# A change to a kernel

A Trainium2 kernel in raw Bass. Each change is traced through the code before it is run; then its result is given, and at the end why.

## The inputs

The reference program's inputs, by name, type and shape:

~~~text
L0_attn_hidden_states: float32 [1, 2048, 512]
L0_attn_w_in: float32 [1284, 512]
L0_attn_conv_w: float32 [768, 4]
L0_attn_conv_b: float32 [768]
L0_attn_A_log: float32 [4]
L0_attn_D: float32 [4]
L0_attn_dt_bias: float32 [4]
L0_attn_w_out: float32 [512, 512]
L0_attn_ln1_w: float32 [512]
L0_attn_ln2_w: float32 [512]
L0_attn_gate_w: float32 [1792, 512]
L0_attn_up_w: float32 [1792, 512]
L0_attn_down_w: float32 [512, 1792]
L0_ffn_qweight: int32 [512, 512]
L0_ffn_scales: float32 [512, 8]
L0_ffn_zeros: float32 [512, 8]
L0_ffn_lora_A: float32 [16, 512]
L0_ffn_lora_B: float32 [512, 16]
L0_ffn_bias: float32 [512]
~~~

## The kernel

This version passes the check below. Parts that the changes do not touch are left out, as marked.

~~~python
import itertools
from contextlib import ExitStack
import concourse.bass as bass
from concourse import mybir
ALU = mybir.AluOpType
ACT = mybir.ActivationFunctionType
F32 = mybir.dt.float32
F16 = mybir.dt.float16
BF16 = mybir.dt.bfloat16
I32 = mybir.dt.int32
AX_X = mybir.AxisListType.X
P = 128
# ... lines 13 to 24 left out
def build(nc, x_in, w_in_t, conv_w, conv_b, a_log, d_skip, dt_bias, w_out_t, ln1_w, ln2_w,
          gate_t, up_t, down_t, q_t, scales_t, zeros_t, lora_a, lora_b_t, bias, out):
    T, DM = x_in.shape
# ... lines 28 to 35 left out
    INTER = gate_t.shape[1]
# ... lines 37 to 39 left out
    CH = ST // P
    NCH = T // P
    PAIR = 2 * P
    NP = INTER // PAIR
    NC = 4
# ... lines 45 to 47 left out
    with ctx:
# ... lines 49 to 57 left out
        xs = sb("xs", [P, NCH, DM])
# ... lines 59 to 88 left out
        S = sb("S", [P, 2, H, P])
# ... lines 90 to 126 left out
        cT = [cT_all[:, 1024 * s:1024 * (s + 1)].rearrange("p (a k t) -> p a k t", a=2, k=KB) for s in range(NC)]
        o_t = [x_t[:, s, :] for s in range(NC)]
# ... lines 129 to 170 left out
        d_d = sb("d_d", [P, 3])
# ... lines 172 to 189 left out
        PS = ctx.enter_context(nc.psum_tensor("PS", [P, 8, 512], F32))
# ... lines 191 to 200 left out
        EARLY_GU = 4
# ... lines 202 to 207 left out
        def bank(b):
            return PS[:, b, :]
        def heads(b):
            return PS[:, b, :].rearrange("p (h q) -> p h q", h=H)
        def chunk_of(t, c):
            return t[:, bass.ds(c, 1), :].rearrange("p o n -> p (o n)")
        def tokens_of(t, c):
            return t[:, :, :, bass.ds(c * P, P)]
# ... lines 216 to 218 left out
        s_o = [sem(f"s_o{k}") for k in range(NC)]
        s_n0T = sem("s_n0T"); s_hT = sem("s_hT"); s_h1 = [sem(f"s_h1{c}") for c in range(CH)]; s_h2T = sem("s_h2T")
        s_acc = [sem(f"s_acc{k}") for k in range(3)]
        s_cT = [sem(f"s_cT{k}") for k in range(NC)]
# ... lines 223 to 244 left out
        e_T, e_thi, e_tlo, e_norm, e_sadd, e_add, e_dn, e_ev, e_p1, = (
            sem(n) for n in "e_T e_thi e_tlo e_norm e_sadd e_add e_dn e_ev e_p1 ".split())
        e_gated_lo, e_down, e_acc, e_w_gu0, e_w_gu1d, e_w_hi, e_fold, e_mk = (
            sem(n) for n in "e_gated_lo e_down e_acc e_w_gu0 e_w_gu1d e_w_hi e_fold e_mk".split())
        e_scx, e_wscale, e_dsx, e_descale, e_c_var, e_c_rstd, e_c_scale = (
            sem(n) for n in "e_scx e_wscale e_dsx e_descale e_c_var e_c_rstd e_c_scale".split())
# ... lines 251 to 255 left out
        def put(key, done, b=None):
            b = next(turn) if b is None else b
            PLAN[key] = b, freed[b]
            freed[b] = done
# ... lines 260 to 263 left out
            if q in (1, 3, 5, 7):
                put(("f", CH + q // 2), (e_x1, CH + q // 2 + 1))
        for c in range(NCH):
            i, j = divmod(c, CH)
            if c + 2 * CH < NCH:
                put(("f", c + 2 * CH), (e_x1, c + 2 * CH + 1))
            if c == 2 * CH + 2:
                put(("mx", 0), (e_wscale, 1))
            if i + 1 < NS:
                put_proj(i + 1, SLOTS[j][0])
            else:
                put(("gu", j, 0), (e_gated, j + 1), B_P[0])
                put(("gu", j, 1), (e_gated, j + 1), B_P[1])
            put(("w", c), (e_x2, c + 1), None if i + 1 < NS else B_P[2])
            if i + 1 < NS:
                for q in SLOTS[j][1:]:
                    put_proj(i + 1, q)
        PLAN["mx", 1] = B_TB, (e_xB_T, NCH)
        def gu_bank(p, n, g):
            return PLAN["gu", n, g][0] if p == 0 and n < EARLY_GU else 2 * (n % 2) + g
        NU = (NP - 1) * 4
        UNITS = [(p, x, u) for p in range(1, NP)
                 for x, u in (((0, 0), (1, 0), (0, 1), (1, 1)) if p == 1 else ((0, 0), (0, 1), (1, 0), (1, 1)))]
        IP1, IP2, IP6, IP7, IP5, IP3, IP4 = range(7)
        FREE_AT = (2, 1, 2, 3, 5, 6, 7)
# ... lines 289 to 300 stand in the diff
        def tile_lo(p, i):
            if p == 0:
                return e_gated_lo, max(ORDERS[0].index(k) for k in (i, NS + i)) + 1
            return e_gated_lo, 2 * NS + 2 * max(m for m in range(NU) if UNITS[m][0] == p and UNITS[m][2] == i // 2) + i % 2 + 1
        def tile_down(p, i):
            if (p, i * CH) in DOWNS:
                return e_dn, DOWNS.index((p, i * CH + CH - 1)) + 1
            return e_down, (i + 1) * CH
        def added(d):
            return s_acc[d % 3], 16 * (d // 3 + 1)
        def d_bank(d):
            return 5 + d % 2
        B_MX = 7
        def p_bank(m, idx):
            return bank((7 * m + idx) % N_P)
        def h2_part(a, k, i):
            return h2[:, a, k, i * ST:(i + 1) * ST]
        block = ctx.enter_context(nc.Block())
        @block.sync
        def _(sp_):
            def load_x(c, j):
                sp_.dma_start(x_t[:, j, :], x_in[bass.ds(c * P, P), :]).then_inc(s_x[j], 16)
            q_v = q_t.rearrange("(k p) n -> p k n", p=P)
            w_in_v = w_in_t.rearrange("(k p) n -> p k n", p=P)
            for k in range(KB):
# ... lines 326 to 338 left out
            def load_pair(p):
                cols = bass.ds(p * PAIR, PAIR)
# ... lines 341 to 343 left out
            def across(dst, src, done):
                out_ = dst.rearrange("p a k t -> p (a k) t")
                sp_.dma_start_transpose(out_, src.rearrange("p a n -> p (a n)")).then_inc(done, 16)
# ... lines 347 to 385 left out
            for p in range(2, NP):
                sp_.wait_ge(e_w_gu1d, p * 2)
                load_pair(p)
            def c_t(c):
                sp_.wait_ge(e_cn_lo, c + 1)
                if c >= NC:
                    sp_.wait_ge(e_cffn, c - NC + 1)
                across(cT[c % NC], c_np[c % NC], s_cT[c % NC])
            for c in range(NC):
                c_t(c)
            for c in range(NCH):
                if c + NC < NCH:
                    c_t(c + NC)
                sp_.wait_ge(e_out, c + 1)
                sp_.dma_start(out[bass.ds(c * P, P), :], o_t[c % NC]).then_inc(s_o[c % NC], 16)
            for k in range(NC):
                sp_.wait_ge(s_o[k], 16 * (NCH // NC))
        @block.gpsimd
        def _(po):
# ... lines 405 to 418 left out
            def xb(c, j):
                po.wait_ge(e_n0_hi, c + 1)
                po.tensor_tensor(x_t[:, j, :], x_t[:, j, :], hb[:, :], ALU.add).then_inc(e_x_bias, 1)
# ... lines 422 to 432 left out
            def scan_d(c, j):
                po.wait_ge(e_S, c + 1)
                po.tensor_tensor(S[:, j % 2, :, :], S[:, j % 2, :, :], d_diag[:, :, :], ALU.add).then_inc(e_SD, 1)
            def rms2(c, j):
                po.wait_ge(e_ssq, c + 1)
                po.tensor_scalar(ms[:, c:c + 1], ssq[:, c:c + 1], DOWN / DM, EPS * DOWN, ALU.mult, ALU.add).then_inc(e_ms, 1)
# ... lines 439 to 441 left out
                po.tensor_tensor(chunk_of(xs, c), chunk_of(xs, c), x2[:, j % 2, :], ALU.add).then_inc(e_xres, 1)
# ... lines 443 to 522 left out
            def t_ready(q, r_):
                if q > 0:
                    po.wait_ge(e_tlo, 4 * (q - 1) + r_ + 1)
            def t_op(q, n):
# ... lines 527 to 539 left out
                elif n == 1:
                    t_ready(q, T3)
                    chain(po.tensor_tensor(t3, b12[1], b11[1], ALU.subtract))
                elif n == 2:
                    po.tensor_tensor(t1, t1, t3, ALU.add).then_inc(e_T, 1)
                elif n == 3:
# ... lines 546 to 548 left out
                elif n == 4:
                    t_ready(q, T2)
                    chain(po.tensor_tensor(t2_, b22[1], b12[1], ALU.subtract))
                elif n == 5:
                    po.tensor_tensor(t3, t3, t2_, ALU.add).then_inc(e_T, 1)
                elif n == 6:
                    po.wait_ge(e_T, 4 * q + 2)
                    chain(po.tensor_tensor(t2_, b22[0], t1, ALU.subtract))
                elif n == 7:
                    po.tensor_tensor(t2_, t2_, b22[1], ALU.add).then_inc(e_T, 1)
                elif n == 8:
# ... lines 560 to 564 left out
            def s_adds(p):
# ... lines 566 to 571 left out
                po.tensor_tensor(s_tmp[0], a21, a22, ALU.add).then_inc(e_sadd, 1)
# ... lines 573 to 577 left out
            def x_add(d):
# ... lines 579 to 581 left out
                elif (p - 1, c) in DOWNS:
                    po.wait_ge(*added(DOWNS.index((p - 1, c))))
                else:
                    po.wait_ge(e_acc, c + 1)
                po.wait_ge(e_ev, d + 1)
                po.dma_start(chunk_of(xs, c), d_tmps[d % 3], accum_op=ALU.add).then_inc(s_acc[d % 3], 16)
# ... lines 588 to 596 left out
            def unit(m):
                p, n = UNITS[m][0], m % 4
                ds = downs_of(m)
                for d in ds:
                    x_add(d)
                if p + 1 < NP and n == 2:
                    s_adds(p + 1)
            for m in range(NU):
# ... lines 605 to 610 left out
            def c_bias(c):
                po.wait_ge(e_cn_hi, c + 1)
                po.tensor_tensor(chunk_of(xs, c), chunk_of(xs, c), hb[:, :], ALU.add).then_inc(e_c_bias, 1)
            for c in range(NC):
                c_norm(c, c % NC)
            for c in range(NCH):
                c_bias(c)
                if c + NC < NCH:
                    c_norm(c + NC, c % NC)
        @block.scalar
        def _(ac):
            def hi0(c, j):
# ... lines 623 to 627 left out
                elif c > CH:
# ... lines 629 to 632 left out
            def tc0(c):
# ... lines 634 to 636 left out
                ac.activation(nT32[c % 2].rearrange("p k t -> p (k t)"), bank(B_TA), ACT.Copy).then_inc(e_n0T, 1)
            def hi1(c, j):
# ... lines 639 to 641 left out
                elif c == CH:
                    ac.wait_ge(s_h1[CH - 1], 16)
                elif c == CH - 1:
# ... lines 645 to 647 left out
                for dst in (hn_of(c), hn_parts(c)[:, 0, :]):
                    last = ac.activation(dst, chunk_of(xs, c), ACT.Identity, scale=r1[:, c, 1:2], bias=b1[:, c, 1:2])
# ... lines 650 to 655 left out
            def renorm(c):
                if c > 0:
                    ac.wait_ge(e_x2, c)
                ac.activation(n1[:, :], chunk_of(xs, c), ACT.Identity, scale=r1[:, c, 0:1], bias=b1[:, c, 0:1]).then_inc(e_n1, 1)
# ... lines 660 to 692 left out
            def cut_a():
                ac.wait_ge(e_wscale, 1)
                hi_gu(0).then_inc(e_w_hi, 1)
            def conv(i, b):
                w = b % 2
                src = bank(PLAN["proj", i, b][0])
# ... lines 699 to 714 left out
            def tanh_z(i, h):
# ... lines 716 to 718 left out
                ac.activation(th[:, 1, :], bank(PLAN["proj", i, CB + h][0]), ACT.Tanh, scale=d_ih[:, :]).then_inc(e_tanh_z, 1)
# ... lines 720 to 724 left out
                    conv(i, q)
                else:
                    tanh_z(i, q - CB)
            def slot_b(i, q):
                if q < CB:
                    tanh(i, q)
            def w_in_hi(piece):
                for k in range(KB):
                    last = ac.activation(w_in[0][:, k, piece], raw_in[:, k, piece], ACT.Copy, scale=lsw[:, k:k + 1])
                last.then_inc(e_whi, 1)
            def step(c):
                i, j = divmod(c, CH)
                a = c + 2 * CH
                if c > 0:
                    i_late, late = (c - 1) // CH + 1, SLOTS[(c - 1) % CH][1:]
                if c + 1 < NCH:
                    scan_ecs(c + 1, (c + 1) % CH)
                    scan1(c + 1, (c + 1) % CH)
                if c > 0 and i_late < NS:
                    for q in late[1:]:
                        slot_a(i_late, q)
                    slot_b(i_late, late[0])
                if a + 1 < NCH:
                    hi0(a + 1, (a + 1) % CH)
                if c > 0 and i_late < NS:
                    for q in late[1:]:
# ... lines 751 to 756 stand in the diff
                    hi1(a, a % CH)
                if c + 1 < NCH:
                    scan2(c + 1, (c + 1) % CH)
                renorm(c)
                if i + 1 < NS:
                    slot_a(i + 1, SLOTS[j][0])
                    slot_b(i + 1, SLOTS[j][0])
                    if j == 0:
                        sp_exp(i + 1)
                else:
                    gate(0, j)
                square(c, j)
                if i + 1 < NS:
                    slot_a(i + 1, SLOTS[j][1])
                if c == 2 * CH + 2:
                    cut_a()
# ... lines 773 to 779 stand in the diff
                for k in range(KB):
                    ac.activation(w_ffn[0][:, k, :], wf[:, k, :], ACT.Copy, scale=sw[:, 0:1]).then_inc(e_fhi, 1)
                ac.wait_ge(e_small, 1)
                conv(0, 0)
                hi0(5, 1)
                conv(0, 1)
                w_in_hi(W_IN_PIECES[2])
                sp_exp(0)
                tanh(0, 0)
                conv(0, 2)
                tanh(0, 1)
                hi1(4, 0)
                hi0(6, 2)
                conv(0, 3)
                tanh(0, 2)
                conv(0, 4)
                tanh(0, 3)
                hi1(5, 1)
                hi0(7, 3)
                conv(0, 5)
                tanh(0, 4)
                tanh_z(0, 0)
                tanh(0, 5)
                hi1(6, 2)
                hi0(8, 0)
# ... lines 805 to 849 left out
            def norm(p, part):
                if part == 0:
                    ac.wait_ge(e_wscale, p + 1)
# ... lines 853 to 890 left out
            def t_hi(q, r_):
                u, k = T_BLOCKS[q]
                if q == 0 and r_ == 0:
                    ac.wait_ge(e_proj, NS * NPL)
                    ac.wait_ge(e_dt_mm, NS)
                if q == 2 and r_ == 0:
                    ac.wait_ge(e_wo, NCH)
                ac.wait_ge(e_T, 4 * q + r_ + 1)
                ac.activation(t_of[u][0][:, r_, k, :], t_tmp[r_], ACT.Copy).then_inc(e_thi, 1)
# ... lines 900 to 907 left out
            def hi_s(m, ab):
# ... lines 909 to 913 left out
                elif x == 0:
# ... lines 915 to 919 left out
                ac.wait_ge(e_gu, 2 * NS + 7 * m + IP1 + 1)
                if m == 0:
                    ac.wait_ge(s_h2T, NCH * 16)
                else:
                    ac.wait_ge(e_add, 7 * (m - 1) + 2)
                ac.activation(p1s, p_bank(m, IP1), ACT.Copy).then_inc(e_p1, 1)
            def evict(d):
                p = DOWNS[d][0]
                ac.wait_ge(e_dn, d + 1)
                if d >= 3:
                    ac.wait_ge(*added(d - 3))
                else:
                    ac.wait_ge(e_xres, NCH)
                ac.activation(d_tmps[d % 3], bank(d_bank(d)), ACT.Copy, scale=d_d[:, p % 3:p % 3 + 1]).then_inc(e_ev, 1)
            def gate(p, n):
                k = order_of(p)[n]
                if n == 0:
                    ac.wait_ge(e_xbc, NS * CB)
                    ac.wait_ge(e_sz, NS * ZB)
                ac.wait_ge(e_gu, n + 1)
                ac.wait_ge(e_descale, 1)
                ac.activation(gt[:, n % 2, :], bank(gu_bank(p, n, 0)), ACT.Tanh, scale=dgh[:, 0:1]).then_inc(e_tanh_g, 1)
                ac.wait_ge(e_gated, n + 1)
                ac.activation(m_of(p, k // NS)[:, 0, k % NS, :], gp[:, n % 2, :], ACT.Copy).then_inc(e_gated_hi, 1)
            prologue()
# ... lines 945 to 952 stand in the diff
                        t_hi(2, r_)
                gate(0, n)
# ... lines 955 to 960 stand in the diff
                        st_a(1, part)
            for part in range(3):
                st_b(1, part)
            def weight_work(p, n, part):
                if n == 0 and p > 1:
                    st_b(p, part)
                elif p + 1 < NP:
                    if n == 2:
                        norm(p + 1, part)
                    if n == 3:
                        st_a(p + 1, part)
            def unit(m):
                p, n = UNITS[m][0], m % 4
                ds = downs_of(m)
                if m > 0:
                    hi_s(m - 1, 0)
# ... lines 977 to 987 stand in the diff
                weight_work(p, n, 1 if n == 2 else 2)
                if len(ds) > 2:
# ... lines 990 to 998 stand in the diff
            hi_s(NU - 1, 0)
            hi_s(NU - 1, 1)
            def c_hi(c, k):
                if c == 0:
                    ac.wait_ge(*added(max(d for d in range(N_D) if d % 3 == 2)))
                ac.wait_ge(e_c_scale, c + 1)
                if c >= NC:
                    ac.wait_ge(s_cT[k], (c // NC) * 16)
                for dst in (c_n[k], c_np[k][:, 0, :]):
                    last = ac.activation(dst, chunk_of(xs, c), ACT.Identity, scale=rC[:, c:c + 1], bias=bC[:, c:c + 1])
                last.then_inc(e_cn_hi, 1)
            for c in range(NCH):
                c_hi(c, c % NC)
        @block.vector
        def _(ve):
            n_self = [0]
            def chain(ins):
                n_self[0] += 1
                ins.then_inc(e_dve, 1)
                ve.wait_ge(e_dve, n_self[0])
            def link(ins, s, count):
                ins.then_inc(s, 1)
                ve.wait_ge(s, count)
            ve.memset(junk[:, :], 0.0).then_inc(e_zero, 1)
            ve.memset(sc[:, :], 0.0).then_inc(e_wzero, 1)
# ... lines 1024 to 1033 left out
            def stats(src, mv, stat, e_link, base, e_ve):
                link(ve.bn_stats(stat, src), e_link, base + 1)
                link(ve.bn_aggr(mv[:, 0:2], stat), e_link, base + 2)
                if mv.shape[-1] > 3:
                    ve.tensor_scalar(mv[:, 2:3], mv[:, 1:2], EPS, None, ALU.add)
                    ve.tensor_scalar(mv[:, 3:4], mv[:, 1:2], (1.0 + EPS) * DOWN, EPS * EPS * DOWN, ALU.mult, ALU.add).then_inc(e_ve, 1)
                else:
                    ve.tensor_scalar(mv[:, 2:3], mv[:, 1:2], EPS, DOWN, ALU.add, ALU.mult).then_inc(e_ve, 1)
# ... lines 1042 to 1048 left out
            def ffn_weight(k):
# ... lines 1050 to 1052 left out
                chain(ve.scalar_tensor_tensor(wf[:, k, :], bank(s_), LORA_SCALE, q_raw[:, k, :], ALU.mult, ALU.mult))
                ve.scalar_tensor_tensor(wf[:, k, :], bank(z), LORA_SCALE, wf[:, k, :], ALU.mult, ALU.add).then_inc(e_wf, 1)
# ... lines 1055 to 1114 left out
            def x1_stats(c, j, b):
                ve.wait_ge(e_ffn, c + 1)
                ve.wait_ge(e_x_bias, c + 1)
                link(ve.scalar_tensor_tensor(chunk_of(xs, c), bank(b), 0.5 / ACT_SCALE if c < CH else d_f[:, :], x_t[:, j, :], ALU.mult, ALU.add),
                     e_x1, c + 1)
                stats(chunk_of(xs, c), mv1[:, c, :], st6[:, 1, :], e_x1_bn, c * 2, e_x1_var)
            def cut_decay(i, k):
# ... lines 1122 to 1127 left out
                elif k == 1:
                    ve.wait_ge(e_cs_cut, base + 1)
                    ve.tensor_tensor(cs_r[0:3 * NT, :], rows[0:3 * NT], cs_b[0:3 * NT, :], ALU.subtract).then_inc(e_cs_cut, 1)
                elif k == 2:
# ... lines 1132 to 1157 left out
            def advance(c, j):
# ... lines 1159 to 1161 left out
                for h in range(H):
                    last = ve.scalar_tensor_tensor(state[:, h, :], state[:, h, :], ecs[:, s, h, P - 1:P], heads(B_SS)[:, h, :],
                                                   ALU.mult, ALU.add)
                last.then_inc(e_state, 1)
            def residual2(c, j):
# ... lines 1167 to 1170 left out
                ve.tensor_tensor(x2[:, j % 2, :], n1[:, :], bank(PLAN["w", c][0]), ALU.add).then_inc(e_x2, 1)
            def taps(i, b, beside=None):
# ... lines 1173 to 1175 left out
                for k in range(NTAP - 1):
                    if k > 0:
                        ve.wait_ge(e_tapx, base + k)
                    ins = ve.scalar_tensor_tensor(xbc[i % 2][:, b, :], pre[:, w, k:k + ST], cw[:, b, k:k + 1], xbc[i % 2][:, b, :],
                                                  ALU.mult, ALU.add)
# ... lines 1181 to 1183 left out
            def silu(i, b):
                ve.wait_ge(e_tanh, i * CB + (b + 1))
                ve.scalar_tensor_tensor(xbc[i % 2][:, b, :], th[:, 0, :], 1.0, xbc[i % 2][:, b, :], ALU.add, ALU.mult).then_inc(e_xbc, 1)
            def silu_z(i, h):
                ve.wait_ge(e_tanh_z, i * ZB + (h + 1))
                ve.scalar_tensor_tensor(szs[i % 2][:, h, :], th[:, 1, :], 1.0, bank(PLAN["proj", i, CB + h][0]), ALU.add, ALU.mult).then_inc(e_sz, 1)
            def fold():
                ve.wait_ge(s_raw, 48)
                lnb = ln2[:, :].unsqueeze(2).broadcast_to([P, KB, PAIR])
                for g in range(2):
                    link(ve.tensor_tensor(raw_gu[:, g, :, :], raw_gu[:, g, :, :], lnb, ALU.mult), e_fold, g + 1)
# ... lines 1195 to 1209 left out
            def mx_bank(p):
                return PLAN["mx", p][0] if p < 2 else B_MX
# ... lines 1212 to 1215 left out
            def scales(p):
                n = [0]
                def lk(ins):
                    n[0] += 1
                    link(ins, e_scx, p * 5 + n[0])
                ve.wait_ge(e_all, 2 + p + 1)
                lk(ve.tensor_copy(mxa3[:, :], PS[:, mx_bank(p), P:P + 3]))
                power_of_two(pw3[:, :], sw3[:, :], mxa3[:, :], lk)
                assert n[0] == 5
                if p > 0:
                    l3 = lsw3[:, :].rearrange("p (g k) -> p g k", g=2)
                    chain(ve.tensor_tensor(l3, sw3[:, 0:2].unsqueeze(2).broadcast_to([P, 2, KB]), ln2[:, :].unsqueeze(1).broadcast_to([P, 2, KB]), ALU.mult))
                ve.sem_inc(e_wscale, 1)
# ... lines 1229 to 1259 left out
            def t_lo(q, r_):
                u, k = T_BLOCKS[q]
                ve.wait_ge(e_thi, 4 * q + r_ + 1)
                ve.tensor_tensor(t_of[u][1][:, r_, k, :], t_tmp[r_], t_of[u][0][:, r_, k, :], ALU.subtract).then_inc(e_tlo, 1)
            def softplus(i, k):
# ... lines 1265 to 1270 left out
                if k == 0:
                    ve.wait_ge(e_dt_mm, i + 1)
                    ve.scalar_tensor_tensor(four(v), four(PS[:, B_TB, DT_AT:DT_AT + NT]), d_i[:, :], rep(dtb), ALU.mult, ALU.add).then_inc(e_spx, 1)
                elif k == 1:
                    ve.wait_ge(e_spx, base + 1)
                    ve.tensor_scalar(m, v, -1.0, None, ALU.mult).then_inc(e_spx, 1)
                elif k == 2:
                    ve.wait_ge(e_spx, base + 2)
                    ve.tensor_tensor(m, m, v, ALU.min).then_inc(e_sp_neg, 1)
                elif k == 3:
                    ve.wait_ge(e_sp_exp, i + 1)
                    ve.tensor_scalar(s1, u, 2.0, None, ALU.add).then_inc(e_spx, 1)
                elif k == 4:
                    ve.wait_ge(e_spx, base + 3)
                    ve.reciprocal(s2, s1).then_inc(e_spx, 1)
                elif k == 5:
                    ve.wait_ge(e_spx, base + 4)
                    ve.tensor_tensor(s1, u, s2, ALU.mult).then_inc(e_spx, 1)
                elif k == 6:
                    ve.wait_ge(e_spx, base + 5)
                    ve.tensor_tensor(s2, s1, s1, ALU.mult).then_inc(e_spx, 1)
                elif k == 7:
                    ve.wait_ge(e_spx, base + 6)
                    ve.tensor_scalar(q, s2, 1.0 / 15, None, ALU.mult).then_inc(e_spx, 1)
                elif k < 14:
                    ve.wait_ge(e_spx, base + (k - 1))
                    ve.scalar_tensor_tensor(q, q, 1.0 / (13 - 2 * (k - 8)), s2, ALU.add, ALU.mult).then_inc(e_spx, 1)
                elif k == 14:
                    ve.wait_ge(e_spx, base + 13)
                    ve.scalar_tensor_tensor(q, q, 1.0, s1, ALU.add, ALU.mult).then_inc(e_spx, 1)
                elif k == 15:
                    ve.tensor_scalar(v, v, 0.0, None, ALU.max).then_inc(e_spx, 1)
                elif k == 16:
                    ve.wait_ge(e_spx, base + 15)
                    ve.scalar_tensor_tensor(dt[:, i % 2, :], q, 2.0, v, ALU.mult, ALU.add).then_inc(e_spx, 1)
# ... lines 1306 to 1366 left out
            def step(c):
# ... lines 1368 to 1405 left out
                    cut_decay(i + 1, 2)
                    cut_decay(i + 1, 3)
                if c == 2 * CH:
                    fold()
                if c == 2 * CH + 1:
                    maxima_gu()
                    maximum_d()
                if c == 2 * CH + 2:
                    scales(0)
                    descale(0)
                if c == 2 * CH + 3:
                    cut_a()
                if i + 1 < NS:
                    slot_a(i + 1, SLOTS[j][0], {1: 9}.get(j))
                    if j == 0:
                        softplus(i + 1, 0)
                        softplus(i + 1, 1)
                        softplus(i + 1, 2)
                else:
                    if j == 0:
                        cut_b()
                    gate_up(0, j)
                residual2(c, j)
                if i + 1 < NS:
                    slot_b(i + 1, SLOTS[j][0])
# ... lines 1431 to 1439 stand in the diff
                    bounds(1)
                if c == 3 * CH + 3:
                    bound_row(1)
            prep0(0, 0)
            zero_rows()
            ffn_weight(0)
            prep0(1, 1)
            ffn_weight(1)
            prep0(2, 2)
            ffn_weight(2)
            ffn_weight(3)
            prep0(3, 3)
            ffn_max()
            x1_stats(0, 0, B_P[0])
            max_row(0)
            x1_stats(1, 1, B_P[1])
            lo1(0, 0)
            ffn_scale()
            x1_stats(2, 2, B_P[0])
            lo1(1, 1)
            w_in_bound()
            clear()
            x1_stats(3, 3, B_P[1])
            max_row(1)
            lo1(2, 2)
# ... lines 1465 to 1470 left out
            def descale(p):
                back = 2.0 ** -W_TOP / ACT_SCALE
                ve.tensor_scalar(dgh[:, p % 2:p % 2 + 1], pw3[:, 0:1], 0.5 * back, None, ALU.mult)
                link(ve.tensor_scalar(d_tmp[:, :], pw3[:, 0:1], pw3[:, 1:2], pw3[:, 2:3], ALU.mult, ALU.mult), e_dsx, p + 1)
                ve.tensor_scalar(d_d[:, p % 3:p % 3 + 1], d_tmp[:, :], 0.5 * back * back / GATED_SCALE * 2.0 ** -W_TOP, None, ALU.mult).then_inc(e_descale, 1)
            def gate_up(p, n):
                s = n
                w = n % 2
                if n == 0:
                    ve.wait_ge(e_hist, NS * CB)
                ve.wait_ge(e_tanh_g, s + 1)
                link(ve.scalar_tensor_tensor(gt[:, w, :], gt[:, w, :], 1.0, bank(gu_bank(p, n, 0)), ALU.add, ALU.mult), e_silu_g, s + 1)
                ve.scalar_tensor_tensor(gp[:, w, :], gt[:, w, :], GATED_SCALE, bank(gu_bank(p, n, 1)), ALU.mult, ALU.mult).then_inc(e_gated, 1)
            def gate_lo(p, n):
                k = order_of(p)[n]
                ve.wait_ge(e_gated_hi, n + 1)
                hi, lo_ = (m_of(p, k // NS)[:, a, k % NS, :] for a in range(2))
                ve.tensor_tensor(lo_, gp[:, n % 2, :], hi, ALU.subtract).then_inc(e_gated_lo, 1)
# ... lines 1489 to 1492 left out
            def down(i):
                for t in range(CH):
                    c = i * CH + t
                    ve.wait_ge(e_down, c + 1)
                    ve.scalar_tensor_tensor(xs[:, c, :], bank(4 + t), d_d[:, 0:1], xs[:, c, :], ALU.mult, ALU.add).then_inc(e_acc, 1)
            def finish_a(m):
                k = m % 2
                ve.wait_ge(e_add, 7 * m + 7)
                ve.scalar_tensor_tensor(u3[k], th_s[0], GATED_SCALE, u3[k], ALU.mult, ALU.mult).then_inc(e_gated, 1)
                ve.wait_ge(e_tanh_g, 2 * NS + 2 * m + 2)
                ve.scalar_tensor_tensor(th_s[1], th_s[1], 1.0, u4, ALU.add, ALU.mult).then_inc(e_silu_g, 1)
            def finish_b(m):
                k = m % 2
                ve.wait_ge(e_silu_g, 2 * NS + 2 * m + 2)
                ve.scalar_tensor_tensor(c22[k], th_s[1], GATED_SCALE, c22[k], ALU.mult, ALU.mult).then_inc(e_gated, 1)
            def lo_s(m, ab):
                p, x, u = UNITS[m]
                hi, lo_ = (m_of(p, x)[:, a, 2 * u + ab, :] for a in range(2))
                ve.wait_ge(e_gated_hi, 2 * NS + 2 * m + ab + 1)
                ve.tensor_tensor(lo_, (c22 if ab else u3)[m % 2], hi, ALU.subtract).then_inc(e_gated_lo, 1)
            def unit(m):
                p, n, k = UNITS[m][0], m % 4, m % 2
                base = 7 * m
                if m > 0:
                    finish_a(m - 1)
                    finish_b(m - 1)
                    lo_s(m - 1, 0)
                ve.wait_ge(e_p1, m + 1)
                ve.wait_ge(e_gu, 2 * NS + base + 2)
# ... lines 1522 to 1527 stand in the diff
                    scales(p + 1)
                    descale(p + 1)
                ve.wait_ge(e_tanh_g, 2 * NS + 2 * m + 1)
                ve.scalar_tensor_tensor(th_s[0], th_s[0], 1.0, c11, ALU.add, ALU.mult).then_inc(e_silu_g, 1)
                ve.wait_ge(e_gu, 2 * NS + base + 4)
                ve.wait_ge(e_add, base + 2)
                ve.tensor_tensor(u3[k], u2, p_bank(m, IP7), ALU.add).then_inc(e_add, 1)
                if n == 0:
                    st_b(p)
                if p + 1 < NP:
                    if n == 1:
                        bound_g(p + 1, 0)
                        bound_g(p + 1, 1)
# ... lines 1541 to 1564 stand in the diff
                stats(chunk_of(xs, c), mvC[:, c, :], st6[:, k % 2, :], e_c_bn, c * 2, e_c_var)
            def c_lo(c, k):
                ve.wait_ge(e_cn_hi, c + 1)
                lo(c_np[k], c_n[k]).then_inc(e_cn_lo, 1)
            def c_out(c, k):
                ve.wait_ge(e_cffn, c + 1)
                ve.wait_ge(e_c_bias, c + 1)
# ... lines 1572 to 1583 stand in the diff
            down(0)
            st_a(1)
            gate_up(0, EARLY_GU + 2)
            gate_lo(0, EARLY_GU + 2)
            down(1)
            for r_ in range(1, 4):
                t_lo(2, r_)
            gate_up(0, EARLY_GU + 3)
            gate_lo(0, EARLY_GU + 3)
            for m in range(NU):
                unit(m)
            finish_a(NU - 1)
# ... lines 1596 to 1606 stand in the diff
                    done += 1
                c_out(c, c % NC)
                if N_LEAD + c < NCH:
                    tail(N_LEAD + c)
        @block.tensor
        def _(pe):
            def product(out_, lhs, rhs, n_k, first=True, last=True):
                todo = [(k, a, b) for k in range(n_k) for a, b in PARTS]
                for n, (k, a, b) in enumerate(todo):
                    ins = pe.matmul(out_, lhs(a, b, k), rhs(a, b, k), start=first and n == 0, stop=last and n == len(todo) - 1)
                return ins
            def ffn_parts(k):
                s_, z = W_BANKS[k % 2]
                cols = slice(k * P, (k + 1) * P)
                if k >= 2:
                    pe.wait_ge(e_wf, k - 1)
                pe.matmul(bank(s_), sel_rows[:, cols], sc[:, :], start=True, stop=True)
                if k == 0:
                    pe.wait_ge(e_zs, 1)
                pe.matmul(bank(z), sel_rows[:, cols], w_rows[:, :], start=True, stop=True).then_inc(e_parts, 1)
            def f(c):
                b, freed = PLAN["f", c]
                if c == CH:
                    pe.wait_ge(e_flo, KB)
                pe.wait_ge(s_n0T, (c - CH + 1) * 16)
                pe.wait_ge(*freed)
                product(bank(b), lambda a, b, k: nT[c % 2][:, a, k, :], lambda a, b, k: w_ffn[b][:, k, :], KB).then_inc(e_ffn, 1)
            def proj(i, q):
# ... lines 1635 to 1647 left out
                product(bank(b), lambda a, b, k: w_in[b][:, k, at:at + P], lambda a, b, k: h2T[a][:, k, tokens], KB).then_inc(e_proj, 1)
# ... lines 1649 to 1722 left out
            def w(c):
# ... lines 1724 to 1729 left out
                for h in range(H):
                    last = pe.matmul(bank(b), y[:, h, (c % CH) * P:(c % CH + 1) * P], w_out[:, h, :], start=h == 0, stop=h == H - 1)
# ... lines 1732 to 1752 left out
            def bound_turn(p):
# ... lines 1754 to 1756 left out
                elif p == 2:
                    pe.wait_ge(e_acc, 2 * CH)
                else:
                    pe.wait_ge(e_wscale, p)
                b = PLAN["mx", p][0] if p < 2 else B_MX
                pe.transpose(PS[0:3, b, 0:P], mx3[:, :], ident[:, :]).then_inc(e_maxT, 1)
            def bound_spread(p):
                b = PLAN["mx", p][0] if p < 2 else B_MX
                pe.wait_ge(e_max1, 2 + p + 1)
                pe.matmul(PS[:, b, P:P + 3], ones3[:, :], mdg[:, :], start=True, stop=True).then_inc(e_all, 1)
            def step(c):
# ... lines 1768 to 1790 left out
                else:
                    gate_up(0, j)
# ... lines 1793 to 1798 left out
            def keep_warm(n):
                for _ in range(n):
                    pe.matmul(bank(B_SS), junk[:, 0:P], junk[:, :], start=True, stop=True)
# ... lines 1802 to 1808 left out
            def first_f(c):
# ... lines 1810 to 1812 left out
                for k in range(KB):
                    if c == 0:
                        pe.wait_ge(e_wf, k + 1)
                    last = pe.matmul(bank(B_P[c % 2]), nT32[c % 2][:, k, :], wf[:, k, :], start=k == 0, stop=k == KB - 1)
# ... lines 1817 to 1848 left out
            def gate_up(p, n):
                k = order_of(p)[n]
                i, x = k % NS, k // NS
                if n == 0:
                    pe.wait_ge(e_w_gu0, 1)
                if k == NS:
                    pe.wait_ge(e_w_gu1d, 1)
                if x == 0:
                    pe.wait_ge(s_h2T, (k + 1) * CH * 16)
                if n < EARLY_GU:
                    for g in range(2):
                        pe.wait_ge(*PLAN["gu", n, g][1])
                elif n == EARLY_GU:
                    pe.wait_ge(e_gated, EARLY_GU)
                else:
                    pe.wait_ge(e_gated, n - 1)
                if n == EARLY_GU + 1:
                    pe.wait_ge(e_x2, NCH)
                    pe.wait_ge(e_wscale, 2)
                for g in range(2):
                    last = product(bank(gu_bank(p, n, g)), lambda a, b, kb: w_gu[b][:, g, kb, x * P:(x + 1) * P],
                                   lambda a, b, kb: h2T[a][:, kb, i * ST:(i + 1) * ST], KB)
                last.then_inc(e_gu, 1)
            for c in range(NCH):
                step(c)
            def gated_product(b, p, c):
                i, t = divmod(c, CH)
                cols = slice(t * P, (t + 1) * P)
                pe.wait_ge(e_w_gu1d, p * 2 + 2)
                pe.wait_ge(*tile_lo(p, i))
                return product(bank(b), lambda a, b_, kb: m_of(p, kb)[:, a, i, cols], lambda a, b_, kb: w_dn[p % 2][:, b_, kb, :], 2)
            def down(i):
                for t in range(CH):
                    n = i * CH + t
                    if n - (CH - 1) > 0:
                        pe.wait_ge(e_acc, n - (CH - 1))
                    gated_product(4 + t, 0, n).then_inc(e_down, 1)
            gate_up(0, EARLY_GU)
            bound_spread(1)
            gate_up(0, EARLY_GU + 1)
            pe.wait_ge(e_state, NCH)
            for n in range(NS + 2, 2 * NS):
                down(n - NS - 2)
                gate_up(0, n)
            def down_in_unit(d):
                if d < 2:
                    pe.wait_ge(e_acc, 2 * CH)
                else:
                    pe.wait_ge(e_ev, d - 1)
                gated_product(d_bank(d), *DOWNS[d]).then_inc(e_dn, 1)
            def seventh(m, idx):
# ... lines 1900 to 1905 left out
                elif n >= N_P:
                    pe.wait_ge(e_add, 7 * ((n - N_P) // 7) + FREE_AT[(n - N_P) % 7])
                elif n < N_P - 1:
                    pe.wait_ge(e_gated, 2 * NS - 1 + n // 2)
                else:
                    pe.wait_ge(e_acc, 2 * CH)
                lhs, rhs = {
                    IP1: (lambda a, k: g[:, a, k, :], lambda a, k: h2_part(a, k, i)),
                    IP2: (lambda a, k: g[:, a, k + 2, :], lambda a, k: h2_part(a, k + 2, i)),
                    IP6: (lambda a, k: s_[:, a, 1, k, :], lambda a, k: tt[a][:, T2, k, :]),
                    IP7: (lambda a, k: s_[:, a, 2, k, :], lambda a, k: tt[a][:, T3, k, :]),
                    IP5: (lambda a, k: s_[:, a, 0, k, :], lambda a, k: tt[a][:, T1, k, :]),
                    IP3: (lambda a, k: s_[:, a, 3, k, :], lambda a, k: h2_part(a, k + 2, i + 1)),
                    IP4: (lambda a, k: up_[:, a, k, :], lambda a, k: tt[a][:, T4, k, :]),
                }[idx]
                product(p_bank(m, idx), lambda a, b, k: lhs(a, k), lambda a, b, k: rhs(b, k), 2).then_inc(e_gu, 1)
            def unit(m):
                p, x, u = UNITS[m]
                if x == 0:
                    pe.wait_ge(e_w_gu0, p + 1)
                else:
                    pe.wait_ge(e_w_gu1d, p * 2 + 1)
                if p == 1:
                    pe.wait_ge(e_tlo, 8 * (u + 1))
                ds = downs_of(m)
                seventh(m, IP1)
                if p + 1 < NP and m % 4 == 2:
                    bound_spread(p + 1)
                seventh(m, IP2)
                down_in_unit(ds[0])
# ... lines 1936 to 1960 stand in the diff
                    pe.wait_ge(e_out, c - NC + 1)
# ... lines 1962 to 1968 stand in the diff
                if N_LEAD + c < NCH:
                    down_tail(N_LEAD + c)
def kernel(L0_attn_hidden_states, L0_attn_w_in, L0_attn_conv_w, L0_attn_conv_b, L0_attn_A_log, L0_attn_D,
           L0_attn_dt_bias, L0_attn_w_out, L0_attn_ln1_w, L0_attn_ln2_w, L0_attn_gate_w, L0_attn_up_w,
           L0_attn_down_w, L0_ffn_qweight, L0_ffn_scales, L0_ffn_zeros, L0_ffn_lora_A, L0_ffn_lora_B, L0_ffn_bias):
    import numpy as np
    import concourse.bacc as bacc
    from concourse.bass_utils import run_bass_kernel_spmd
    x = np.asarray(L0_attn_hidden_states)
    def columns(v):
        return np.asarray(v).reshape(-1, P).T
    arrays = {
        "x_in": x.reshape(-1, x.shape[-1]),
        "w_in_t": np.asarray(L0_attn_w_in).T,
        "conv_w": np.asarray(L0_attn_conv_w),
        "conv_b": columns(L0_attn_conv_b),
        "a_log": np.asarray(L0_attn_A_log).reshape(1, -1),
        "d_skip": np.asarray(L0_attn_D).reshape(1, -1),
        "dt_bias": np.asarray(L0_attn_dt_bias).reshape(1, -1),
        "w_out_t": np.asarray(L0_attn_w_out).T,
        "ln1_w": columns(L0_attn_ln1_w),
        "ln2_w": columns(L0_attn_ln2_w),
        "gate_t": np.asarray(L0_attn_gate_w).T,
        "up_t": np.asarray(L0_attn_up_w).T,
        "down_t": np.asarray(L0_attn_down_w).T,
# ... lines 1994 to 2007 left out
~~~

## The check

Each version is built for the chip and then run in the instruction-level simulator with its race detector on. The run must end, and the outputs must be finite and agree with the reference within bounds. A version can fail by a data race, a semaphore race, a deadlock, NaN or inf, wrong values, a read of memory that it has not written, or a refusal by the build. The simulator fills memory that was never written with NaN and refuses most reads of bytes that still belong to an earlier tile.

## Change 1, to the kernel above

~~~diff
--- before.py
+++ after.py
@@ -289,12 +289,13 @@
         N_P = 5
         DOWNS = [(0, c) for c in range(2 * CH, NCH)] + [(p, c) for p in range(1, NP - 1) for c in range(NCH)]
         N_D = len(DOWNS)
-        N_LEAD = 9
-        TAIL_BANKS = (5, 6, 7, 4)
+        N_LEAD = 6
+        def tail_bank(t):
+            return B_MX if t < CH else (5, 6, 7, 4)[t % 4]
         T_BLOCKS = [(u, k) for u in range(2) for k in range(2)]
         def downs_of(m):
-            n = 2 if m < 4 else 4
-            first = 2 * m if m < 4 else 8 + 4 * (m - 4)
+            n = (4, 2, 1, 1)[m] if m < 4 else 4
+            first = (0, 4, 6, 7)[m] if m < 4 else 8 + 4 * (m - 4)
             return list(range(first, first + n))
         def last_unit(p, x):
             return max(m for m in range(NU) if UNITS[m][:2] == (p, x))
@@ -751,6 +752,8 @@
                         slot_b(i_late, q)
                 if c > 0:
                     hi2(c - 1, (c - 1) % CH)
+                if c == 3 * CH + 1:
+                    t_hi(0, 3)
                 if c + 1 < NCH:
                     scan_decay(c + 1, (c + 1) % CH)
                 if a < NCH:
@@ -773,7 +776,7 @@
                 if c == 2 * CH + 3:
                     cut_b()
                 if c == 3 * CH:
-                    for r_ in range(4):
+                    for r_ in range(3):
                         t_hi(0, r_)
             def prologue():
                 hi0(4, 0)
@@ -945,8 +948,6 @@
             for c in range(NCH):
                 step(c)
             hi2(NCH - 1, CH - 1)
-            for r_ in range(4):
-                t_hi(1, r_)
             for n in range(EARLY_GU, 2 * NS):
                 if n == 2 * NS - 1:
                     for r_ in range(1, 4):
@@ -955,6 +956,8 @@
                 if n == EARLY_GU:
                     for part in range(3):
                         norm(1, part)
+                    for r_ in range(4):
+                        t_hi(1, r_)
                 if n == EARLY_GU + 1:
                     t_hi(2, 0)
                     for part in range(3):
@@ -977,11 +980,15 @@
                 copy_p1(m)
                 if m > 0:
                     hi_s(m - 1, 1)
+                if m == 1:
+                    for r_ in range(4):
+                        t_hi(3, r_)
                 evict(ds[0])
                 tanh_s(m, 0)
                 if n != 2:
                     weight_work(p, n, 0)
-                evict(ds[1])
+                if len(ds) > 1:
+                    evict(ds[1])
                 weight_work(p, n, 0 if n == 2 else 1)
                 if len(ds) > 2:
                     evict(ds[2])
@@ -990,9 +997,6 @@
                     evict(ds[3])
                 if n == 2:
                     weight_work(p, n, 2)
-                if m == 1:
-                    for r_ in range(4):
-                        t_hi(3, r_)
                 tanh_s(m, 1)
             for m in range(NU):
                 unit(m)
@@ -1431,9 +1435,10 @@
                 else:
                     gate_lo(0, j)
                 if c == 3 * CH:
-                    for r_ in range(4):
+                    for r_ in range(3):
                         t_lo(0, r_)
                 if c == 3 * CH + 1:
+                    t_lo(0, 3)
                     bound_g(1, 0)
                 if c == 3 * CH + 2:
                     bound_g(1, 1)
@@ -1522,6 +1527,9 @@
                 ve.tensor_tensor(c11, p1s, p_bank(m, IP2), ALU.add).then_inc(e_add, 1)
                 if m > 0:
                     lo_s(m - 1, 1)
+                if m == 1:
+                    for r_ in range(4):
+                        t_lo(3, r_)
                 ve.wait_ge(e_gu, 2 * NS + base + 3)
                 ve.tensor_tensor(u2, p1s, p_bank(m, IP6), ALU.add).then_inc(e_add, 1)
                 if p + 1 < NP and n == 2:
@@ -1541,24 +1549,29 @@
                         bounds(p + 1)
                     if n == 3:
                         st_a(p + 1)
+                if m == NU - 1:
+                    tail(0)
                 ve.wait_ge(e_gu, 2 * NS + base + 5)
                 ve.tensor_tensor(u4, u2, p_bank(m, IP5), ALU.add).then_inc(e_add, 1)
                 ve.wait_ge(e_add, base + 3)
                 ve.tensor_tensor(c22[k], u3[k], p_bank(m, IP5), ALU.add).then_inc(e_add, 1)
+                if m == NU - 1:
+                    tail(1)
                 ve.wait_ge(e_gu, 2 * NS + base + 6)
                 ve.wait_ge(e_add, base + 4)
                 ve.tensor_tensor(u4, u4, p_bank(m, IP3), ALU.add).then_inc(e_add, 1)
+                if m == NU - 1:
+                    tail(2)
                 ve.wait_ge(e_gu, 2 * NS + base + 7)
                 ve.tensor_tensor(u3[k], u3[k], p_bank(m, IP4), ALU.subtract).then_inc(e_add, 1)
-                if m == 1:
-                    for r_ in range(4):
-                        t_lo(3, r_)
+                if m == NU - 1:
+                    tail(3)
                 if p + 1 < NP and n == 1:
                     bound_row(p + 1)
             def tail(t):
                 ve.wait_ge(e_dn, N_D + t + 1)
                 ve.wait_ge(*added(DOWNS.index((NP - 2, t))))
-                link(ve.scalar_tensor_tensor(chunk_of(xs, t), bank(TAIL_BANKS[t % 4]), d_d[:, (NP - 1) % 3:(NP - 1) % 3 + 1], chunk_of(xs, t), ALU.mult, ALU.add),
+                link(ve.scalar_tensor_tensor(chunk_of(xs, t), bank(tail_bank(t)), d_d[:, (NP - 1) % 3:(NP - 1) % 3 + 1], chunk_of(xs, t), ALU.mult, ALU.add),
                      e_acc, 2 * CH + t + 1)
                 c_stats(t, t)
             def c_stats(c, k):
@@ -1572,12 +1585,12 @@
                 if c >= NC:
                     ve.wait_ge(s_o[k], (c // NC) * 16)
                 ve.scalar_tensor_tensor(o_t[k], bank(k), d_f[:, :], chunk_of(xs, c), ALU.mult, ALU.add).then_inc(e_out, 1)
+            gate_up(0, EARLY_GU)
+            scales(1)
+            descale(1)
+            gate_lo(0, EARLY_GU)
             for r_ in range(4):
                 t_lo(1, r_)
-            gate_up(0, EARLY_GU)
-            gate_lo(0, EARLY_GU)
-            scales(1)
-            descale(1)
             gate_up(0, EARLY_GU + 1)
             gate_lo(0, EARLY_GU + 1)
             t_lo(2, 0)
@@ -1596,11 +1609,13 @@
             finish_b(NU - 1)
             lo_s(NU - 1, 0)
             lo_s(NU - 1, 1)
-            for t in range(N_LEAD):
-                tail(t)
-                if t >= NC:
-                    c_lo(t - NC, (t - NC) % NC)
-            done = N_LEAD - NC
+            c_lo(0, 0)
+            c_lo(1, 1)
+            tail(4)
+            c_lo(2, 2)
+            tail(5)
+            c_lo(3, 3)
+            done = 4
             for c in range(NCH):
                 while done < min(c + NC + 1, NCH):
                     c_lo(done, done % NC)
@@ -1936,25 +1951,38 @@
                 seventh(m, IP6)
                 if len(ds) > 2:
                     down_in_unit(ds[1])
+                if m == NU - 1:
+                    down_tail(0)
                 seventh(m, IP7)
-                down_in_unit(ds[len(ds) // 2])
+                if len(ds) > 1:
+                    down_in_unit(ds[len(ds) // 2])
+                if m == NU - 1:
+                    down_tail(1)
                 seventh(m, IP5)
                 if len(ds) > 2:
                     down_in_unit(ds[3])
+                if m == NU - 1:
+                    down_tail(2)
                 seventh(m, IP3)
+                if m == NU - 1:
+                    down_tail(3)
                 if p + 1 < NP and m % 4 == 1:
                     bound_turn(p + 1)
                 seventh(m, IP4)
             def down_tail(t):
-                if t < 2:
+                if t == 0:
+                    pe.wait_ge(e_wscale, NP)
+                elif t < CH:
+                    pe.wait_ge(e_acc, 2 * CH + t)
+                elif t < CH + 2:
                     pe.wait_ge(e_ev, N_D)
-                elif t == 2:
-                    pe.wait_ge(e_wscale, NP)
-                elif t == 3:
+                elif t == CH + 2:
+                    pe.wait_ge(e_acc, 2 * CH + CH)
+                elif t == CH + 3:
                     pe.wait_ge(e_add, 7 * NU)
                 else:
                     pe.wait_ge(e_acc, 2 * CH + t - 3)
-                gated_product(TAIL_BANKS[t % 4], NP - 1, t).then_inc(e_dn, 1)
+                gated_product(tail_bank(t), NP - 1, t).then_inc(e_dn, 1)
             def c_f(c, k):
                 pe.wait_ge(s_cT[k], (c // NC + 1) * 16)
                 if c >= NC:
@@ -1962,7 +1990,7 @@
                 product(bank(k), lambda a, b, kb: cT[k][:, a, kb, :], lambda a, b, kb: w_ffn[b][:, kb, :], KB).then_inc(e_cffn, 1)
             for m in range(NU):
                 unit(m)
-            for t in range(N_LEAD):
+            for t in range(CH, N_LEAD):
                 down_tail(t)
             for c in range(NCH):
                 c_f(c, c % NC)
~~~

### Trace

1. The diff, in order.
 - Header: `N_LEAD` goes from 9 to 6, `tail_bank` is `B_MX` (7) for t < CH and otherwise comes from (5,6,7,4), and `downs_of` gives units 0..3 4/2/1/1 downs.
 - Scalar: `t_hi(0,3)` moves to step 3*CH+1. `t_hi(1,*)` moves behind `norm(1)`. `t_hi(3,*)` moves ahead of `evict(ds[0])` in unit 1. `evict(ds[1])` becomes conditional.
 - Vector: `t_lo` moves to match, `scales(1)`/`descale(1)` go before `gate_lo(0,4)`, and `tail(0..3)` go inside unit NU-1. The end sequence is rewritten.
 - **Tensor**: `down_tail(0..3)` are interleaved into unit NU-1, with new waits on `e_wscale` and `e_acc`, and the later loop starts at CH.

2. Sizes. `c == 3*CH` lies in the last slab and `e_gated` follows `EARLY_GU = 4` with n up to 2*NS, so the code is consistent with CH = 4, NS = 4, NCH = 16. The size of `DOWNS` is N_D = 8 + 16(NP-2). New `downs_of`: unit 0 gives 0..3, unit 1 gives 4,5, unit 2 gives 6, unit 3 gives 7, unit 4 gives 8..11. The last unit gives 8+4(NU-5)..8+4(NU-5)+3. With NU = 4(NP-1) this ends at N_D-1. Every down occurs once and in order.

3. Early units on the tensor queue. Unit 0: ds[0], ds[1], `ds[4 // 2]` = ds[2], ds[3]. Unit 1: ds[0], then `ds[2 // 2]` = ds[1]. Units 2 and 3: only ds[0]. The scalar queue evicts the same numbers. Down 2 waits for `e_ev` 1, and down 3 for `e_ev` 2, both from evicts already ahead in unit 0. Evict 3 waits for `added(0)`, which Pool issues after `e_ev` 1. This closes.

4. T block 0. Scalar issues `t_hi(0,3)` early in step 13 and vector does `t_lo(0,3)` at the end of step 13, waiting for `e_thi` 4. Counts stay in order. Where Pool runs `t_op(1,...)`, whose `t_ready` waits for `e_tlo`, is in omitted lines. No verdict rests on it.

5. T block 1. Scalar: `gate(0,4)`, `norm(1,*)` waiting `e_wscale` 2, then `t_hi(1,*)`. Vector: `gate_up(0,4)`, `scales(1)`, `descale(1)`, `gate_lo(0,4)`, `t_lo(1,*)`. Would norm wait behind t_lo? `scales(1)` increments `e_wscale` before `t_lo(1)` waits, and its own `e_all` 3+1 comes from `bound_spread(1)` behind tensor `gate_up(0,4)`. `descale(1)` writes `dgh[:,1]` and `d_d[:,1]`, while gate reads `dgh[:,0:1]`. The printed part closes; the rest of `norm` is omitted.

6. T block 3. Scalar unit 1: `hi_s(0,1)`, `t_hi(3,*)`, `evict(4)`. Vector unit 1: `lo_s(0,1)`, then `t_lo(3,*)`, waiting for `e_thi` 16. Neither printed wait needs the other's later work. Pool's placement of `t_op(3,...)` is omitted. Tensor unit 2 waits for `e_tlo` 16, which arrives earlier than before.

7. Bank 7 for the tails. The last mx use of `B_MX` is for p = NP-1, read by `scales(NP-1)`, whose `sem_inc(e_wscale, 1)` reaches NP. `down_tail(0)` waits for that. Its operand wait is `tile_lo(NP-1, 0)`: the largest unit with u = 0 is NU-2, so the count is 2*NS+2*(NU-2)+1, reached by `lo_s(NU-2,0)` at the start of vector unit NU-1. Down tail 0 can therefore run.

8. Semaphore `e_dn` in unit NU-1. Both `down_in_unit` and `down_tail` end in `.then_inc(e_dn, 1)`. With ds = N_D-4..N_D-1, tensor order and the count after each is:
 - ds[0]: N_D-3
 - ds[1]: N_D-2
 - down_tail(0): N_D-1
 - IP7, then ds[2]: N_D
 - down_tail(1): N_D+1
 - IP5, then ds[3]: N_D+2
 - down_tail(2): N_D+3
 - IP3, down_tail(3): N_D+4
 
 The Trainium skill's TensorE page has matmuls finish in program order, so these counts are exact.

9. Does `evict(ds[2])` still follow its product? For d = N_D-2 it does `ac.wait_ge(e_dn, d + 1)`, that is N_D-1. That count is met by down_tail(0), which writes bank 7. Down N_D-2 writes `d_bank` = 5 + (N_D-2)%2 = 5, and is issued only after IP7. The other wait, `added(d-3)` = down N_D-5, belongs to the unit before and is met. Nothing else in the scalar order between `evict(ds[1])` and `evict(ds[2])` waits on a later tensor product: `weight_work` does nothing for p+1 = NP, n = 3.

10. Does the tensor side hold back instead? Down N_D-2 waits for `e_ev` d-1 = N_D-3, so for evict N_D-4 only; `tile_lo` and `e_w_gu1d` do not involve evict N_D-2. IP7 waits for an `e_add` of unit NU-2. So the scalar read of bank 5 in evict N_D-2 and the matmul writes of down N_D-2 into bank 5 have no order. The Trainium skill's PSUM page makes a TensorE write and a ScalarE read of one bank and quadrant without ordering a collision. Timing also puts them near each other: evict N_D-2 becomes ready as down_tail(0) ends, before or while IP7 runs.

11. The tails themselves. Vector `tail(0)` waits for `e_dn` N_D+1. Before down_tail(1) the count is only N_D. `down_tail(1)` waits for `e_acc` 2*CH+1 = 9, which only `tail(0)` gives. Tensor and vector wait on each other, on every schedule. This stall lies after down N_D-2 on the tensor queue, so the conflicting write of step 10 is issued first, and the scalar read does not depend on either stalled queue.

12. Remaining places. After the units, `c_lo(0..3)`, `tail(4)`, `tail(5)` and `done = 4` cover each index once. `down_tail(4)` and `(5)` use banks 5 and 6 after `e_ev` N_D, `(6)` uses bank 7 after `e_acc` 12, `(7)` bank 4 after `e_add` 7*NU. These waits are sound taken alone.

13. Weighing. Two faults share one cause, the shared `e_dn` count with tails interleaved. The unordered read of bank 5 by evict N_D-2 is missing its order on every schedule and both accesses execute before the queues stall. The cycle between `tail(0)` and `down_tail(1)` is also certain, but it shows only once nothing can advance. The forecast is a data race on the down bank, with deadlock as the second possibility should the stall be reported first.

Verdict before the run: it fails with a data race (chance of passing: 2 in 100).

### Result

The version failed with a data race.

~~~text
PsumBankConflict: PSUM bank conflict (core 0): Activation READ(PS) and the earlier PE WRITE(PS) both use PSUM bank 5, partitions 0-31, and nothing orders them: the earlier instruction is PE instruction #3037 and engine Activation is only synchronized with PE instructions through #3025.
Prior Instruction I-9444 :  PE Matmult out=[dt.float32@PS_set+2560:[[4096, 128], [1, 512]]] in=[dt.float16@pre_set+512:[[2060, 128], [1, 512]], dt.float16@w_out_set+3840:[[4096, 128], [1, 128]]] start_tensor_calc=False stop_tensor_calc=True tile_size=(128, 128) tile_position=(0, 0)  update:S[e_dn]++1
Current Instruction I-2962 : ACT Activation wait:S[s_acc2]>=448 out=[dt.float32@n0_set:[[512, 128], [1, 512]]] in=[dt.float32@PS_set+2560:[[4096, 128], [1, 512]], 0, dt.float32@d_d_set+2:[[3, 128], [1, 1]], 0] func=ActivationFunctionType.Copy  update:S[e_ev]++1
~~~

## Trying a fix

Step 9 found this. Entry `s_acc2>=448` marks `evict(86)`, with N_D 88: its wait for `e_dn` 87 ends at `down_tail(0)`, apparently PE #3025, before down 86 at #3037. Tails need another count, as step 11 also requires; `e_down` is finished at 8.

~~~diff
--- before.py
+++ after.py
@@ -1570,5 +1570,5 @@
                     bound_row(p + 1)
             def tail(t):
-                ve.wait_ge(e_dn, N_D + t + 1)
+                ve.wait_ge(e_down, 2 * CH + t + 1)
                 ve.wait_ge(*added(DOWNS.index((NP - 2, t))))
                 link(ve.scalar_tensor_tensor(chunk_of(xs, t), bank(tail_bank(t)), d_d[:, (NP - 1) % 3:(NP - 1) % 3 + 1], chunk_of(xs, t), ALU.mult, ALU.add),
@@ -1983,5 +1983,5 @@
                 else:
                     pe.wait_ge(e_acc, 2 * CH + t - 3)
-                gated_product(tail_bank(t), NP - 1, t).then_inc(e_dn, 1)
+                gated_product(tail_bank(t), NP - 1, t).then_inc(e_down, 1)
             def c_f(c, k):
                 pe.wait_ge(s_cT[k], (c // NC + 1) * 16)
~~~

`e_dn` again counts only the 88 downs, so `evict(86)` waits for its own product. Each tail waits for its own `e_down` count, 9 onward, so `tail(0)` no longer needs `down_tail(1)`. No semaphore is added, and the early waits for at most 8 stay valid. The main risk is a buffer shared in left-out lines that the earlier tail statistics now reach sooner. Chance of passing: 77 in 100.

The patched version passed the check.

The run confirms the patch: the check passes, and no second fault shows in the simulator, though the patched version was not run on a chip. It cures the fault, since `e_dn` again counts only the entries of `DOWNS` in order. It adds no needless order and gives up none of the change, with the tails still inside the last unit. Neither hunk was tested alone. The buffer risk in left-out lines, a guess, did not appear.

## Why change 1 failed

`evict(d)` trusts one cumulative count: `ac.wait_ge(e_dn, d + 1)` means product d is finished only while the first d + 1 increments of `e_dn` are those of entries 0 to d of `DOWNS`. This rule comes from the code.

The kernel before the change ran every `down_tail` after all units, which kept the count in order.

A chip would be exposed as well: the read may take the bank before the product is written, and the Trainium skill's PSUM page says overlapping TensorE and ScalarE accesses to one bank and quadrant raise an error and can return wrong data.

The trace in hindsight. The forecast was right. Step 8 decided it by counting `e_dn` through the last unit, and steps 9 and 10 named the evict and the bank of the read that the message prints. These three steps hold.

N_D = 88 rests on step 2's inferred CH and NCH and on the read being the last unit's `ds[2]`. Steps 4, 5 and 6 left Pool's `t_op` placement and part of `norm` open, in left-out lines. The failure does not test them, though the patched version keeps those moves and passes. Step 10's remark on timing was a guess.

The second fault, the cycle of step 11, did not show in the failing run, which stopped at the bank conflict. The patched version does not have it: `tail(0)` waits for `e_down` 9, which `down_tail(0)` gives.

To carry over. When a change adds or moves increments of a cumulative semaphore among others, recount it in the new issue order for every waiter: here each `evict(d)`, which waits for `e_dn` d + 1, each `tail(t)`, and each wait on a count from `tile_down`.
